# A change to a kernel

A Trainium2 kernel in raw Bass. Each change is traced through the code before it is run; then its result is given, and at the end why.

## The inputs

From the reference program:

~~~python
kernel_name = 'mk_decoder_postln_d1_seqx_r4_9f4146'
~~~

The reference program's inputs, by name, type and shape:

~~~text
x: float32 [8, 512, 256]
ctx_1024: float32 [8, 512, 256]
fside_BxSxS2_0: float32 [8, 512, 512]
L0_attn_wq: float32 [256, 256]
L0_attn_bq: float32 [256]
L0_attn_wk: float32 [256, 256]
L0_attn_bk: float32 [256]
L0_attn_wv: float32 [256, 256]
L0_attn_bv: float32 [256]
L0_attn_wo: float32 [256, 256]
L0_attn_bo: float32 [256]
L0_attn_gamma: float32 [256]
L0_attn_beta: float32 [256]
L0_xattn_Wq: float32 [256, 256]
L0_xattn_bq: float32 [256]
L0_xattn_Wk: float32 [256, 256]
L0_xattn_bk: float32 [256]
L0_xattn_Wv: float32 [256, 256]
L0_xattn_bv: float32 [256]
L0_xattn_beta_risk: float32 []
L0_xattn_beta_prio: float32 []
L0_xattn_beta_impl: float32 []
L0_ffn_router_w: float32 [8, 256]
L0_ffn_w1: float32 [8, 1024, 256]
L0_ffn_b1: float32 [8, 1024]
L0_ffn_w2: float32 [8, 256, 1024]
L0_ffn_b2: float32 [8, 256]
~~~

## The kernel

This version passes the check below. Parts that the changes do not touch are left out, as marked.

~~~python
from contextlib import ExitStack
import concourse.bass as bass
from concourse import mybir
F32 = mybir.dt.float32
BF16 = mybir.dt.bfloat16
FP16 = mybir.dt.float16
I32 = mybir.dt.int32
U32 = mybir.dt.uint32
ALU = mybir.AluOpType
ACT = mybir.ActivationFunctionType
AX = mybir.AxisListType
P = 128
E = 256
ET = E // P
HEADS = 4
HT = 32
G = 16
D = 16
S = 512
NJ = S // P
B = 8
T = B * S
UNITS = T // P
QB = S // P
TERMS = 6
KROWS = TERMS * D
VW = 50
NE = 8
FF = 1024
FC = FF // P
REGION = T + P
XW = E + 2
TILES = (2 * T + NE * (P - 1)) // P + 1
# ... lines 34 to 38 left out
        self.base, self.mul, self.add = base, mul, add
# ... lines 40 to 46 left out
def at(count):
    if not isinstance(count, Count):
        return count
    return count.add if isinstance(count.base, int) else count.base * count.mul + count.add
class Unit:
    def __init__(self, base, off, total=UNITS):
        self.base, self.off, self.total = base, off, total
# ... lines 54 to 60 left out
    def real(self):
        return not self.fixed() or 0 <= self.off < self.total
    def among_first(self, k):
        return self.fixed() and self.off < k
    def first(self):
        return self.among_first(1)
def build_decoder(nc, a, out):
    ctx = ExitStack()
    with ctx:
# ... lines 70 to 77 left out
        x2_dram = nc.dram_tensor("x2_dram", (UNITS, P, E), F32).ap()
        identf = sb("identf", [P, P], F32)
        identb = sb("identb", [P, P], BF16)
        before = sb("before", [P, P], BF16)
        onesb = sb("onesb", [P, P], BF16)
        iota8 = sb("iota8", [P, NE], F32)
        ids = sb("ids", [P, 2], F32)
# ... lines 85 to 90 left out
        bvx = sb("bvx", [P, E], F32)
        betas = sb("betas", [P, 3], F32)
        coef = sb("coef", [P, 2], F32)
        rw = sb("rw", [P, ET, NE], F32)
# ... lines 95 to 109 left out
        bqkv = carve(3 * E, arena1)
        q32 = carve(3 * E, arena1)
        xq = carve(G * TERMS * D // 2, arena1).bitcast(BF16).rearrange("p (g a d) -> p g a d", g=G, a=TERMS)
        xk = carve(G * TERMS * D // 2, arena1).bitcast(BF16).rearrange("p (g a d) -> p g a d", g=G, a=TERMS)
        xv = carve(G * VW // 2, arena1).bitcast(BF16).rearrange("p (g w) -> p g w", g=G)
        xt = carve(4 * E, arena1).rearrange("p (u e t) -> p u e t", u=4, e=ET)
        ct = carve(4 * E, arena1).rearrange("p (u e t) -> p u e t", u=4, e=ET)
# ... lines 117 to 121 left out
        wvx = square(carve(ET * E, arenaf))
        phs = carve(S, arenaf)
        att = carve(S, arenaf)
        p5 = carve(S, arenaf)
# ... lines 126 to 128 left out
        nmx = sb("nmx", [P, 2, 16], F32)
        xm = sb("xm", [P, 3, 16], BF16)
        xmr = sb("xmr", [P, 2, 16], F32)
        mrow = sb("mrow", [P, P], BF16)
# ... lines 133 to 138 left out
        z1 = sb("z1", [P, E], F32)
        st = sb("st", [P, 3, 6], F32)
        mv = sb("mv", [P, 3, 2], F32)
        ve = sb("ve", [P, 3], F32)
        rs = sb("rs", [P, 3], F32)
        x1 = sb("x1", [P, 2, E], F32)
# ... lines 145 to 147 left out
        vx = sb("vx", [P, 2 * QB * E], F32)
        nmx5 = sb("nmx5", [P, 2], F32)
        sum5 = sb("sum5", [P, 2], F32)
        y2 = sb("y2", [P, E], F32)
        pl = sb("pl", [P, 2, 2, XW], F32)
        x2t = sb("x2t", [P, ET, P], F32)
        lg = sb("lg", [P, NE], F32)
# ... lines 155 to 157 left out
        oh = sb("oh", [P, 2, NE], F32)
        chosen = sb("chosen", [P, NE], BF16)
        gate = sb("gate", [P, 3], F32)
        base = sb("base", [P, NE], F32)
        ohb = sb("ohb", [P, 2, NE], F32)
        slotf = sb("slotf", [P, 2], F32)
        slot = sb("slot", [P, 2, 2], U32)
        cnt = sb("cnt", [P, NE], F32)
# ... lines 166 to 193 left out
        fout = arena2[:, 4 * E:8 * E].rearrange("p (u e) -> p u e", u=4)
        pm = ps("pm", [P, 2, S], F32)
        pe_ = ps("pe", [P, 2, S], F32)
        pv = ps("pv", [P, 2, S], F32)
# ... lines 198 to 203 stand in the diff
        s_xt = [sem(f"xt_loaded{g}") for g in range(4)]
        s_xp = [sem(f"x_phi_loaded{g}") for g in range(4)]
        s_pqk = sem("proj_qk_done")
        s_pvv = sem("proj_v_done")
        s_q32 = sem("q32_written")
# ... lines 209 to 212 left out
        s_rep = sem("parts_replicated")
        s_tr = sem("stack_transposed")
        s_stk = sem("stack_written")
        s_vs = [sem(f"values_moved{g}") for g in range(4)]
        s_mxq = sem("max_scores")
        s_red = sem("max_reduced")
        s_xm = sem("max_parts")
        s_mt = sem("max_transposed")
        s_mrow = sem("max_row_written")
# ... lines 222 to 226 left out
        s_vsum = sem("value_bank_read")
# ... lines 228 to 232 left out
        s_l1 = sem("ln1_steps")
        s_l2 = sem("ln2_steps")
        s_rs1 = sem("rstd1")
        s_rs2 = sem("rstd2")
        s_x1 = sem("x1_written")
        s_x1t = sem("x1_transposed")
# ... lines 239 to 243 left out
        s_vt = sem("vx_done")
        s_vte = sem("vx_written")
        s_ph = sem("phi_scaled")
        s_s = sem("cross_scores")
        s_t = sem("cross_max")
        s_e5 = sem("cross_exp")
        s_pt = sem("cross_p_transposed")
        s_pte = sem("cross_pt_written")
        s_pv5 = sem("cross_values")
        s_l5 = sem("ln5_steps")
        s_rs5 = sem("rstd5")
        s_x2 = sem("x2_written")
        s_pl2 = sem("x2_second_copy")
        s_x2d = [sem(f"x2_stored{g}") for g in range(2)]
        s_x2t = sem("x2_transposed")
        s_x2te = sem("x2t_written")
        s_rt = sem("router_done")
        s_rc = sem("choice_steps")
        s_e2 = sem("gate_exp")
        s_pf = sem("prefix_done")
        s_rd = sem("slot_steps")
# ... lines 265 to 289 left out
        loads = [
# ... lines 291 to 293 left out
            (bvx[:], a["bvx"].partition_broadcast(P)), (bqx[:], a["bqx"]), (bkx[:], a["bkx"]),
            (betas[:, 0:1], a["beta_risk"].partition_broadcast(P)),
            (betas[:, 1:2], a["beta_prio"].partition_broadcast(P)),
            (betas[:, 2:3], a["beta_impl"].partition_broadcast(P)),
# ... lines 298 to 304 stand in the diff
            def __init__(self, base, off):
                self.base, self.off, self.looped = base, off, base is not None
        def own(eng, b, most=6):
            copy = eng.alloc_register(f"stage_base{nc.next_id()}")
            eng.reg_mov(copy, b)
            return eng.snap(copy, min_val=1, max_val=most)
        def run(eng, iteration):
            for n in range(-3, 4):
                iteration(stages(Iteration(None, n)), False)
            with eng.Fori(1, 7) as b:
# ... lines 315 to 321 stand in the diff
                iteration(Unit(0, n, TILES))
            with eng.Fori(1, TILES // 4 - 1) as b:
                base = own(eng, b, TILES // 4 - 2)
                for r in range(4):
                    iteration(Unit(base, r, TILES))
            for n in range(TILES - 4, TILES + 1):
                iteration(Unit(0, n, TILES))
        def run_last(eng, iteration):
            for n in range(4):
                iteration(Unit(0, n))
            with eng.Fori(1, UNITS // 4) as b:
                base = own(eng, b, UNITS // 4 - 1)
# ... lines 334 to 337 left out
        def _(sp):
# ... lines 339 to 341 left out
            def load_t(u):
                if not u.real():
                    return
                if not (u.among_first(4)):
                    sp.wait_ge(s_vt, at(u.n - 3))
                sp.dma_start(xt[:, u.r], a["xt"][bass.ds(at(u.n), 1)].rearrange("o p e t -> p (o e) t")).then_inc(s_xt[u.r], 16)
                sp.dma_start(ct[:, u.r], a["ct"][bass.ds(at(u.n), 1)].rearrange("o p e t -> p (o e) t")).then_inc(s_xt[u.r], 16)
            def iteration(st_, _):
                load_t(st_["front"].plus(1))
                i = st_["soft"]
                if i.real():
                    if not (i.among_first(4)):
# ... lines 354 to 369 stand in the diff
                    sp.nop(nofuse=True)
                    if not (u.among_first(4)):
                        sp.wait_ge(s_pv, at(4 * u.n - 12))
                    for hh in range(HEADS):
# ... lines 374 to 378 left out
            sp.wait_ge(s_pv, 4 * UNITS)
# ... lines 380 to 386 left out
            def fetch(t):
# ... lines 388 to 391 left out
                row = sp.value_load(table[0:1, 0, bass.ds(at(t.n), 1)], min_val=0, max_val=NE * REGION)
# ... lines 393 to 411 left out
        def _(pool):
# ... lines 413 to 422 left out
            pool.iota(ids[:], [[1, 2]], base=0, channel_multiplier=2, allow_small_or_imprecise_dtypes=True).then_inc(s_k, 1)
# ... lines 424 to 427 left out
            pool.affine_select(out=before[:], in_=before[:], compare_op=ALU.is_ge, fill=0.0, base=-1,
                               pattern=[[1, P]], channel_multiplier=-1).then_inc(s_k, 1)
            pool.wait_ge(s_w, NLOADS)
            pool.wait_ge(s_k, NCONST)
            def rstd(which, ready, count, done):
# ... lines 433 to 442 stand in the diff
                        pool.wait_ge(s_exp, at(16 * soft.n + k + 1))
                        pool.tensor_tensor(low[:, c0:c0 + S], prob[:, c0:c0 + S], prob_hi[:, 2 * c0 + 1:2 * c0 + 2 * S:2],
                                           ALU.subtract).then_inc(s_lo, 1)
                    if k == 4 and attn.real():
                        pool.wait_ge(s_xp[attn.r], at(32 * attn.b + 32))
                        if not attn.first():
# ... lines 449 to 466 stand in the diff
                pool.indirect_dma_start(sorted_x, bass.IndirectOffsetOnAxis(ap=padto[:, e:e + 1], axis=0),
                                        pad[:], None, bounds_check=NE * REGION + P - 1).then_inc(s_padd, 16)
            pool.dma_start(sorted_x[NE * REGION:NE * REGION + P, :], pad[:]).then_inc(s_padd, 16)
# ... lines 470 to 489 left out
        def _(pe):
# ... lines 491 to 493 left out
            def bank(z, reader, count):
                if z in read:
                    pe.wait_ge(read[z][0], at(read[z][1]))
# ... lines 497 to 508 stand in the diff
                    for e in range(ET):
                        last = nc.tensor.matmul(pz[:, 0, :], xt[:, front.r, e, :], wqkv[:, e, 0:2 * E], start=e == 0, stop=e == ET - 1)
                    last.then_inc(s_pqk, 1)
                if k == 1 and front.real():
                    bank(1, s_q32, 2 * front.n + 2)
                    for e in range(ET):
                        last = nc.tensor.matmul(pz[:, 1, 0:E], xt[:, front.r, e, :], wqkv[:, e, 2 * E:3 * E], start=e == 0, stop=e == ET - 1)
                    last.then_inc(s_pvv, 1)
                if k == 2 and cross.real():
                    pe.wait_ge(s_x1, at(cross.n + 1))
                    bank(0, s_x1te, cross.n + 1)
# ... lines 520 to 525 stand in the diff
                    for e in range(ET):
                        last = nc.tensor.transpose(pz[:, 1, e * P:e * P + P], pl[:, route.r % 2, 0, e * P:e * P + P], identf[:])
                    last.then_inc(s_x2t, 1)
                if k == 4 and cross.real():
                    bank(0, s_qte, cross.n + 1)
                    for m in range(ET):
# ... lines 532 to 602 stand in the diff
                    read[0] = (s_l5, 5 * st_["cross"].plus(-1).n + 2)
                    read[1] = (s_vte, st_["peak"].plus(-1).n + 1)
                for k in range(16):
                    hh, j = divmod(k, NJ)
                    q0 = hh * S
                    if peak.real():
                        if k == 0:
                            pe.wait_ge(s_stk, at(4 * peak.n + 4))
                        if not (peak.first() and k < 2):
                            pe.wait_ge(s_red, at(16 * peak.n + k - 1))
                        nc.tensor.matmul(pm[:, k % 2, :], qs[peak.r][0:KROWS, q0 + j * P:q0 + j * P + P],
                                         ks[peak.r][0:KROWS, q0:q0 + S], start=True, stop=True).then_inc(s_mxq, 1)
                    if soft.real():
                        if k == 0:
                            pe.wait_ge(s_mr[soft.r], at(48 * soft.b + 48))
                        if not (soft.first() and k < 2):
                            pe.wait_ge(s_exp, at(16 * soft.n + k - 1))
                        nc.tensor.matmul(pe_[:, k % 2, :], ks[soft.r][0:KROWS + 3, q0 + j * P:q0 + j * P + P],
                                         qs[soft.r][0:KROWS + 3, q0:q0 + S], start=True, stop=True).then_inc(s_qkt, 1)
                    u = soft if k >= 6 else st_["attn"]
                    if u.real():
                        hv, c = divmod((k - 6) % 16, NJ)
                        if c == 0:
                            pe.wait_ge(s_lo, at(16 * u.n + 4 * hv + 4))
                            if hv == 0:
# ... lines 628 to 633 stand in the diff
                            v = vs[:, u.r, hv, jj * VW:jj * VW + 3 * D + 1]
                            nc.tensor.matmul(dst, prob_hi[:, 2 * p0 + 1:2 * p0 + 2 * P:2], v, start=jj == 0, stop=False)
                            last = nc.tensor.matmul(dst, low[:, p0:p0 + P], v, start=False, stop=jj == NJ - 1)
                        if c == NJ - 1:
# ... lines 638 to 678 left out
        def _(act):
# ... lines 680 to 682 left out
            def stack_evac(n, front, z):
                dst = (qs if n < 2 else ks)[front.r]
                h = n % 2
                act.wait_ge(s_tr, at(4 * front.n + n + 1))
                o = dst[0:KROWS, :].rearrange("p (h g s) -> p g h s", h=HEADS, g=G)[:, 8 * h:8 * h + 8]
                act.activation(o, zb(z)[0:KROWS, :].rearrange("p (g h s) -> p g h s", g=8, h=HEADS), ACT.Copy).then_inc(s_stk, 1)
# ... lines 689 to 703 stand in the diff
                        act.wait_ge(s_tr, at(4 * front.n))
                        act.wait_ge(s_vs[before_.r], at(256 * before_.b + 256))
                    act.activation(xq[:, :, 0, :], q32[:, 0:E].rearrange("p (g d) -> p g d", g=G), ACT.Copy)
                    act.activation(xk[:, :, 0, :], q32[:, E:2 * E].rearrange("p (g d) -> p g d", g=G), ACT.Copy)
                    act.activation(xv[:, :, 0:D], q32[:, 2 * E:3 * E].rearrange("p (g d) -> p g d", g=G), ACT.Copy).then_inc(s_h, 1)
                if k == 3 and cross.real():
                    act.wait_ge(s_x1t, at(cross.n + 1))
# ... lines 711 to 717 stand in the diff
                    act.activation(xv[:, :, D:2 * D], q32[:, 2 * E:3 * E].rearrange("p (g d) -> p g d", g=G), ACT.Copy).then_inc(s_m, 1)
                if k == 4 and route.real():
                    act.wait_ge(s_x2t, at(route.n + 1))
                    if not route.first():
                        act.wait_ge(s_rt, at(route.n))
                    act.activation(x2t[:], pz[:, 1, 0:E].rearrange("p (e t) -> p e t", e=ET), ACT.Copy).then_inc(s_x2te, 1)
# ... lines 724 to 730 left out
                if k == 6 and peak.real():
                    act.wait_ge(s_kt, at(peak.n + 1))
                    if not peak.among_first(8) and peak.r == 0:
                        act.wait_ge(s_s, at(4 * peak.b - 4))
                    par = at(peak.b) % 2
                    for m in range(ET):
# ... lines 737 to 756 stand in the diff
                    v = pz[0:64, 1, :].rearrange("p (h e a s) -> p a e h s", h=HEADS, e=ET, a=2)
# ... lines 758 to 767 stand in the diff
                    act.activation(p5t[:], pz[:, 0, :].rearrange("p (j t) -> p j t", j=QB), ACT.Copy).then_inc(s_pte, 1)
            def iteration(st_, _):
                soft = st_["soft"]
                for k in range(16):
                    if soft.real():
                        hh, j = divmod(k, NJ)
                        c0 = (hh * NJ + j) * S
                        if j == 0 and not soft.first():
                            act.wait_ge(s_pv, at(4 * soft.n - 3 + hh))
                        act.wait_ge(s_qkt, at(16 * soft.n + k + 1))
                        act.activation(prob[:, c0:c0 + S], pe_[:, k % 2, :], ACT.Exp, scale=0.25).then_inc(s_exp, 1)
# ... lines 779 to 805 left out
        def _(dve):
# ... lines 807 to 813 left out
            def groups(t):
                return t.rearrange("p (g d) -> p g d", g=G)
            def stats(src, w, s, n0):
# ... lines 817 to 822 left out
                dve.tensor_scalar(ve[:, w:w + 1], mv[:, w, 1:2], EPS, None, ALU.add).then_inc(s, 1)
            def average(q, u):
                dve.wait_ge(s_pv, at(4 * u.n + 2 * q + 2))
                v = pv[:, q, 0:8 * VW].rearrange("p (a w) -> p a w", w=VW)
                dve.tensor_reduce(psums[:], v[:, :, 0:3 * D].rearrange("p a (t d) -> p a d t", t=3), AX.X, ALU.add)
                dve.reciprocal(prec[:], v[:, :, 3 * D]).then_inc(s_vsum, 1)
                dve.wait_ge(s_vsum, at(2 * u.n + q + 1))
                if q == 0 and not u.first():
                    dve.wait_ge(s_ctr, at(u.n))
# ... lines 832 to 840 stand in the diff
                        old = route.plus(-2)
                        uses = 2 * old.b + old.r // 2
# ... lines 843 to 891 stand in the diff
                        dve.wait_ge(s_e5, at(cross.n))
                    dve.nop(nofuse=True)
                    dve.tensor_tensor_reduce(out=att[:], in0=pz[:, 0, :], in1=phs[:], scale=1.0, scalar=-3.0e38,
# ... lines 895 to 904 stand in the diff
                    dve.wait_ge(s_rc, at(c0 + 2))
                    dve.nop(nofuse=True)
                    dve.max_index(topi[:], top[:], lg[:]).then_inc(s_rc, 1)
                    dve.tensor_tensor(gate[:, 0:1], top[:, 1:2], top[:, 0:1], ALU.subtract).then_inc(s_rc, 1)
                    dve.wait_ge(s_rc, at(c0 + 4))
                    dve.tensor_copy(topf[:], topi[:, 0:2]).then_inc(s_rc, 1)
                    dve.wait_ge(s_rc, at(c0 + 5))
                    for c in range(2):
# ... lines 913 to 926 stand in the diff
                    dve.wait_ge(s_l2, at(c0 + 1))
                    dve.tensor_tensor(z1[:], z1[:], gamma[:], ALU.mult).then_inc(s_l2, 1)
# ... lines 929 to 946 stand in the diff
                    dve.scalar_tensor_tensor(out=y2[:], in0=pz[:, 0, 0:E], scalar=sum5[:, 1:2], in1=x1[:, cross.r % 2, :],
# ... lines 948 to 967 stand in the diff
                        dve.tensor_reduce(nmx[:, peak.r % 2, k:k + 1], pm[:, k % 2, :], AX.X, ALU.max, negate=True).then_inc(s_red, 1)
                    side(k, st_)
            run(dve, iteration)
            dve.wait_ge(s_rd, 7 * UNITS)
            dve.tensor_copy(pad[:, E + 1:E + 2].bitcast(I32), iotap[:, 1:2]).then_inc(s_pad, 1)
            dve.tensor_scalar(padf[:], cnt[:], iotap[:, 0:1], None, ALU.add).then_inc(s_pad, 1)
# ... lines 974 to 1033 left out
            def last(u):
                if u.real():
                    c0 = 4 * u.n
# ... lines 1037 to 1099 left out
~~~

## The check

Each version is built for the chip and then run in the instruction-level simulator with its race detector on. The run must end, and the outputs must be finite and agree with the reference within bounds. A version can fail by a data race, a semaphore race, a deadlock, NaN or inf, wrong values, a read of memory that it has not written, or a refusal by the build. The simulator fills memory that was never written with NaN and refuses most reads of bytes that still belong to an earlier tile.

## Change 1, to the kernel above

~~~diff
--- before.py
+++ after.py
@@ -198,6 +198,11 @@
         pz = ps("pz", [P, 2, S], F32)
         def zb(bank):
             return pz[:, bank, :].bitcast(BF16)
+        VEND = 2 * NJ * VW
+        mrow_t = pv[:, 0, VEND:VEND + P // 2].bitcast(BF16)
+        scores8 = pv[:, 1, VEND:VEND + NE]
+        prefix = pv[:, 1, VEND + NE:VEND + 2 * NE]
+        totals = pv[:, 1, VEND + 2 * NE:VEND + 3 * NE]
         s_w = sem("weights_loaded")
         s_k = sem("constants_made")
         s_c2 = sem("coef_made")
@@ -298,7 +303,8 @@
         ]
         NLOADS = 16 * len(loads)
         NCONST = 16
-        LEADS = dict(front=3, peak=2, row=1, soft=0, attn=-1, cross=-2, route=-3, place=-4)
+        STACKS = [8, 11, 12, 13]
+        LEADS = dict(front=3, peak=2, row=1, soft=0, attn=-1, cross=-2, route=-3)
         def stages(i):
             return {name: Unit(i.base[name] if i.looped else 0, i.off + lead) for name, lead in LEADS.items()}
         class Iteration:
@@ -315,7 +321,7 @@
                 base = {name: own(eng, b) for name in LEADS}
                 for r in range(4):
                     iteration(stages(Iteration(base, r)), r == 0)
-            for n in range(28, 36):
+            for n in range(28, 35):
                 iteration(stages(Iteration(None, n)), n == 28)
         def run_tiles(eng, iteration):
             for n in range(-1, 4):
@@ -354,16 +360,16 @@
                         sp.wait_ge(s_ph, at(i.n - 3))
                     sp.dma_start(xin[:, i.r], a["x"][bass.ds(at(i.n), 1)].rearrange("o t e -> (o t) e")).then_inc(s_xp[i.r], 16)
                     sp.dma_start(phi[:, i.r], a["phi"][bass.ds(at(i.n), 1)].rearrange("o t e -> (o t) e")).then_inc(s_xp[i.r], 16)
+                u = st_["route"]
+                if u.real():
+                    sp.wait_ge(s_x2, at(u.n + 1))
+                    sp.dma_start(x2_dram[bass.ds(at(u.n), 1)].rearrange("o t e -> (o t) e"), pl[:, u.r % 2, 0, 0:E]).then_inc(s_x2d[u.r % 2], 16)
                 u = st_["row"]
                 if u.real():
                     sp.wait_ge(s_mrow, at(u.n + 1))
                     for t in range(3):
                         sp.dma_start(qs[u.r][KROWS + t:KROWS + t + 1, :].rearrange("o (m q) -> o m q", q=P),
                                      mrow[16 * t:16 * t + 16, :]).then_inc(s_mr[u.r], 16)
-                u = st_["route"]
-                if u.real():
-                    sp.wait_ge(s_x2, at(u.n + 1))
-                    sp.dma_start(x2_dram[bass.ds(at(u.n), 1)].rearrange("o t e -> (o t) e"), pl[:, u.r % 2, 0, 0:E]).then_inc(s_x2d[u.r % 2], 16)
                 u = st_["front"]
                 if u.real():
                     sp.wait_ge(s_xv, at(u.n + 1))
@@ -433,10 +439,14 @@
                 pool.wait_ge(ready, at(count))
                 pool.tensor_tensor(rs[:, which:which + 1], ve[:, which:which + 1], half[:], ALU.pow).then_inc(done, 1)
             def iteration(st_, _):
-                soft, attn, route, place = st_["soft"], st_["attn"], st_["route"], st_["place"]
+                soft, attn, route = st_["soft"], st_["attn"], st_["route"]
                 if route.real():
                     rstd(2, s_l5, 5 * route.n + 5, s_rs5)
                 for k in range(16):
+                    if k == 11 and attn.real():
+                        rstd(0, s_l1, 4 * attn.n + 4, s_rs1)
+                    if k == 14 and attn.real():
+                        rstd(1, s_l2, 6 * attn.n + 6, s_rs2)
                     if soft.real():
                         hh, j = divmod(k, NJ)
                         c0 = (hh * NJ + j) * S
@@ -449,18 +459,14 @@
                             pool.wait_ge(s_x1, at(attn.n))
                         pool.tensor_tensor(xb[:, 0, :], xin[:, attn.r, :], bo[:], ALU.add).then_inc(s_xb, 1)
                         pool.tensor_tensor(xb[:, 1, :], xin[:, attn.r, :], beta[:], ALU.add).then_inc(s_xb, 1)
-                    if k == 7 and place.real():
-                        pool.wait_ge(s_rd, at(7 * place.n + 7))
-                        pool.wait_ge(s_pl2, at(place.n + 1))
-                        g = place.r % 2
+                    if k == 13 and route.real():
+                        pool.wait_ge(s_rd, at(7 * route.n + 7))
+                        pool.wait_ge(s_pl2, at(route.n + 1))
+                        g = route.r % 2
                         pool.nop(nofuse=True)
                         for c in range(2):
                             pool.indirect_dma_start(sorted_x, bass.IndirectOffsetOnAxis(ap=slot[:, g, c:c + 1], axis=0),
                                                     pl[:, g, c, :], None, bounds_check=NE * REGION + P - 1).then_inc(s_sc[g], 16)
-                    if k == 14 and attn.real():
-                        rstd(0, s_l1, 4 * attn.n + 4, s_rs1)
-                    if k == 15 and attn.real():
-                        rstd(1, s_l2, 6 * attn.n + 6, s_rs2)
             run(pool, iteration)
             pool.wait_ge(s_pad, 3)
             for e in range(NE):
@@ -497,12 +503,7 @@
                 read[z] = (reader, count)
             def side(k, st_):
                 front, peak, row, attn = st_["front"], st_["peak"], st_["row"], st_["attn"]
-                cross, route, place = st_["cross"], st_["route"], st_["place"]
-                if k == 0 and row.real():
-                    pe.wait_ge(s_xm, at(4 * row.n + 4))
-                    bank(1, s_mrow, row.n + 1)
-                    pe.nop(nofuse=True)
-                    nc.tensor.transpose(zb(1)[0:48, 0:P], xm[:].rearrange("p a b -> p (a b)"), identb[:]).then_inc(s_mt, 1)
+                cross, route = st_["cross"], st_["route"]
                 if k == 0 and front.real():
                     pe.wait_ge(s_xt[front.r], at(32 * front.b + 32))
                     bank(0, s_q32, 2 * front.n + 1)
@@ -520,6 +521,12 @@
                     for e in range(ET):
                         last = nc.tensor.transpose(pz[:, 0, e * P:e * P + P], x1[:, cross.r % 2, e * P:e * P + P], identf[:])
                     last.then_inc(s_x1t, 1)
+                if k == 3 and row.real():
+                    if attn.real():
+                        pe.wait_ge(s_vsum, at(2 * attn.n + 1))
+                    pe.wait_ge(s_xm, at(4 * row.n + 4))
+                    pe.nop(nofuse=True)
+                    nc.tensor.transpose(mrow_t[0:48, :], xm[:].rearrange("p a b -> p (a b)"), identb[:]).then_inc(s_mt, 1)
                 if k == 3 and route.real():
                     pe.wait_ge(s_x2, at(route.n + 1))
                     bank(1, s_x2te, route.n + 1)
@@ -532,71 +539,72 @@
                         for e in range(ET):
                             last = nc.tensor.matmul(pz[:, 0, m * P:m * P + P], wqx[:, e, m * P:m * P + P], x1t[:, e, :], start=e == 0, stop=e == ET - 1)
                     last.then_inc(s_qt, 1)
-                if k == 4 and place.real():
-                    pe.wait_ge(s_rc, at(8 * place.n + 8))
-                    bank(1, s_rd, 7 * place.n + 5)
-                    nc.tensor.matmul(pz[:, 1, 0:NE], before[:], chosen[:], start=True, stop=True)
-                    nc.tensor.matmul(pz[:, 1, NE:2 * NE], onesb[:], chosen[:], start=True, stop=True).then_inc(s_pf, 1)
                 if k == 5 and peak.real():
                     bank(1, s_kte, peak.n + 1)
                     for m in range(ET):
                         for e in range(ET):
                             last = nc.tensor.matmul(pz[:, 1, m * P:m * P + P], wkx[:, e, m * P:m * P + P], ct[:, peak.r, e, :], start=e == 0, stop=e == ET - 1)
                     last.then_inc(s_kt, 1)
-                if 6 <= k < 10 and front.real():
-                    if k == 6:
-                        pe.wait_ge(s_rep, at(front.n + 1))
-                    src = xq if k < 8 else xk
-                    z = k % 2
-                    bank(z, s_stk, 4 * front.n + k - 5)
-                    for t in range(8):
-                        g = 8 * (k % 2) + t
-                        group = 4 * (g % 4) + g // 4
-                        last = nc.tensor.transpose(zb(z)[0:KROWS, t * P:t * P + P], src[:, group].rearrange("p a d -> p (a d)"), identb[:])
-                    last.then_inc(s_tr, 1)
-                if k == 10 and cross.real():
+                if k == 6 and cross.real():
                     pe.wait_ge(s_kte, at(4 * cross.b + 4))
                     bank(0, s_t, 2 * cross.n + 1)
                     par = at(cross.b) % 2
                     for e in range(ET):
                         last = nc.tensor.matmul(pz[:, 0, :], qxt[:, e, :], kx[:, bass.ds(par * (ET * S) + e * S, S)], start=e == 0, stop=e == ET - 1)
                     last.then_inc(s_s, 1)
-                if k == 11 and attn.real():
+                if k == 7 and attn.real():
                     pe.wait_ge(s_c, at(2 * attn.n + 2))
                     bank(1, s_ct, attn.n + 1)
                     pe.nop(nofuse=True)
                     for hh in range(HEADS):
                         last = nc.tensor.transpose(pz[0:64, 1, hh * P:hh * P + P], cx[:, hh * 64:hh * 64 + 64], identf[:])
                     last.then_inc(s_ctr, 1)
-                if k == 12 and route.real():
+                if k == 8 and route.real():
                     pe.wait_ge(s_x2te, at(route.n + 1))
-                    bank(0, s_rc, 8 * route.n + 1)
+                    if attn.real():
+                        pe.wait_ge(s_vsum, at(2 * attn.n + 2))
                     for e in range(ET):
-                        last = nc.tensor.matmul(pz[:, 0, 0:NE], x2t[:, e, :], rw[:, e, :], start=e == 0, stop=e == ET - 1)
+                        last = nc.tensor.matmul(scores8, x2t[:, e, :], rw[:, e, :], start=e == 0, stop=e == ET - 1)
                     last.then_inc(s_rt, 1)
-                if k == 13 and attn.real():
+                if k == 9 and attn.real():
                     bank(1, s_l1, 4 * attn.n + 1)
                     for e in range(ET):
                         last = nc.tensor.matmul(pz[:, 1, 0:E], cxt[:, e, :], wo[:, e, :], start=e == 0, stop=e == ET - 1)
                     last.then_inc(s_o, 1)
-                if k == 14 and cross.real():
+                if k in STACKS and front.real():
+                    n, z = STACKS.index(k), k % 2
+                    if n % 2 == 0:
+                        pe.wait_ge(s_rep, at(2 * front.n + 1 + n // 2))
+                    bank(z, s_stk, 4 * front.n + n + 1)
+                    for t in range(8):
+                        g = 8 * (n % 2) + t
+                        group = 4 * (g % 4) + g // 4
+                        last = nc.tensor.transpose(zb(z)[0:KROWS, t * P:t * P + P], (xq if n < 2 else xk)[:, group].rearrange("p a d -> p (a d)"),
+                                                   identb[:])
+                    last.then_inc(s_tr, 1)
+                if k == 10 and cross.real():
                     pe.wait_ge(s_e5, at(cross.n + 1))
                     bank(0, s_pte, cross.n + 1)
                     for j in range(QB):
                         last = nc.tensor.transpose(pz[:, 0, j * P:j * P + P], p5[:, j * P:j * P + P], identf[:])
                     last.then_inc(s_pt, 1)
-                if k == 15 and peak.real():
-                    bank(1, s_vte, peak.n + 1)
-                    for e in range(ET):
-                        last = nc.tensor.matmul(pz[:, 1, 0:E], ct[:, peak.r, e, :], wvx[:, e, :], start=e == 0, stop=e == ET - 1)
-                    last.then_inc(s_vt, 1)
-                if k == 15 and cross.real():
+                if k == 11 and route.real():
+                    pe.wait_ge(s_rc, at(8 * route.n + 8))
+                    nc.tensor.matmul(prefix, before[:], chosen[:], start=True, stop=True)
+                    nc.tensor.matmul(totals, onesb[:], chosen[:], start=True, stop=True).then_inc(s_pf, 1)
+                if k == 14 and cross.real():
+                    pe.wait_ge(s_pte, at(cross.n + 1))
                     pe.wait_ge(s_vte, at(4 * cross.b + 4))
                     bank(0, s_l5, 5 * cross.n + 2)
                     par = at(cross.b) % 2
                     for j in range(QB):
                         last = nc.tensor.matmul(pz[:, 0, 0:E], p5t[:, j, :], vx[:, bass.ds(par * (QB * E) + j * E, E)], start=j == 0, stop=j == QB - 1)
                     last.then_inc(s_pv5, 1)
+                if k == 15 and peak.real():
+                    bank(1, s_vte, peak.n + 1)
+                    for e in range(ET):
+                        last = nc.tensor.matmul(pz[:, 1, 0:E], ct[:, peak.r, e, :], wvx[:, e, :], start=e == 0, stop=e == ET - 1)
+                    last.then_inc(s_vt, 1)
             def iteration(st_, entry):
                 peak, soft = st_["peak"], st_["soft"]
                 if entry:
@@ -628,6 +636,10 @@
                                 pe.wait_ge(s_vs[u.r], at(256 * u.b + 256))
                             if hv % 2 == 0 and not u.first():
                                 pe.wait_ge(s_vsum, at(2 * u.n + hv // 2 - 1))
+                            if hv == 0 and st_["row"].real():
+                                pe.wait_ge(s_mrow, at(st_["row"].n + 1))
+                            if hv == 2 and st_["route"].real():
+                                pe.wait_ge(s_rd, at(7 * st_["route"].n + 5))
                         dst = pv[:, hv // 2, (hv % 2) * NJ * VW + c * VW:(hv % 2) * NJ * VW + c * VW + 3 * D + 1]
                         for jj in range(NJ):
                             p0 = (hv * NJ + jj) * S + c * P
@@ -689,15 +701,15 @@
             def side(k, st_):
                 front, peak, row, attn = st_["front"], st_["peak"], st_["row"], st_["attn"]
                 cross, route = st_["cross"], st_["route"]
-                if k == 1 and row.real():
+                if k == 4 and row.real():
                     act.wait_ge(s_mt, at(row.n + 1))
                     if not row.first():
                         act.wait_ge(s_mr[row.plus(-1).r], at(48 * row.plus(-1).b + 48))
-                    act.activation(mrow[0:48, :], zb(1)[0:48, 0:P], ACT.Copy).then_inc(s_mrow, 1)
-                if k == 1 and route.real():
+                    act.activation(mrow[0:48, :], mrow_t[0:48, :], ACT.Copy).then_inc(s_mrow, 1)
+                if k == 3 and route.real():
                     act.wait_ge(s_x2, at(route.n + 1))
                     act.activation(pl[:, route.r % 2, 1, 0:E], pl[:, route.r % 2, 0, 0:E], ACT.Copy).then_inc(s_pl2, 1)
-                if k == 2 and front.real():
+                if k == 3 and front.real():
                     act.wait_ge(s_q32, at(2 * front.n + 2))
                     if not front.first():
                         before_ = front.plus(-1)
@@ -711,7 +723,7 @@
                     if not cross.first():
                         act.wait_ge(s_qt, at(cross.n))
                     act.activation(x1t[:], pz[:, 0, 0:E].rearrange("p (e t) -> p e t", e=ET), ACT.Copy).then_inc(s_x1te, 1)
-                if k == 4 and front.real():
+                if k == 5 and front.real():
                     act.wait_ge(s_r, at(front.n + 1))
                     act.activation(xq[:, :, 3, :], q32[:, 0:E].rearrange("p (g d) -> p g d", g=G), ACT.Copy)
                     act.activation(xk[:, :, 1, :], q32[:, E:2 * E].rearrange("p (g d) -> p g d", g=G), ACT.Copy)
@@ -737,20 +749,14 @@
                         last = act.activation(kx[:, bass.ds(par * (ET * S) + m * S + peak.r * P, P)], pz[:, 1, m * P:m * P + P],
                                               ACT.Identity, bias=bkx[:, m:m + 1])
                     last.then_inc(s_kte, 1)
-                if 7 <= k < 11 and front.real():
-                    stack_evac(k - 7, front, (k - 7) % 2)
-                if k == 8 and cross.real():
+                if k - 1 in STACKS and front.real():
+                    stack_evac(STACKS.index(k - 1), front, (k - 1) % 2)
+                if k == 1 and cross.real():
                     act.wait_ge(s_xp[cross.r], at(32 * cross.b + 32))
                     if not cross.first():
                         act.wait_ge(s_t, at(2 * cross.n - 1))
                     act.activation(phs[:], phi[:, cross.r, :], ACT.Copy, scale=coef[:, 1:2]).then_inc(s_ph, 1)
-                if k == 11 and cross.real():
-                    act.wait_ge(s_t, at(2 * cross.n + 2))
-                    if not cross.first():
-                        act.wait_ge(s_pt, at(cross.n))
-                        act.wait_ge(s_l5, at(5 * cross.n - 3))
-                    act.activation(p5[:], att[:], ACT.Exp, bias=nmx5[:, 1:2], scale=1.0 / 16, accum_out=sum5[:, 0:1]).then_inc(s_e5, 1)
-                if k == 12 and attn.real():
+                if k == 8 and attn.real():
                     act.wait_ge(s_ctr, at(attn.n + 1))
                     if not attn.first():
                         act.wait_ge(s_o, at(attn.n))
@@ -758,10 +764,16 @@
                     for par in range(2):
                         last = act.activation(cxt[64 * par:64 * par + 64].rearrange("p e (h s) -> p e h s", h=HEADS), v[:, par], ACT.Copy)
                     last.then_inc(s_ct, 1)
-                if k == 14 and route.real():
+                if k == 8 and cross.real():
+                    act.wait_ge(s_t, at(2 * cross.n + 2))
+                    if not cross.first():
+                        act.wait_ge(s_pt, at(cross.n))
+                        act.wait_ge(s_l5, at(5 * cross.n - 3))
+                    act.activation(p5[:], att[:], ACT.Exp, bias=nmx5[:, 1:2], scale=1.0 / 16, accum_out=sum5[:, 0:1]).then_inc(s_e5, 1)
+                if k == 9 and route.real():
                     act.wait_ge(s_rc, at(8 * route.n + 4))
                     act.activation(gate[:, 1:2], gate[:, 0:1], ACT.Exp).then_inc(s_e2, 1)
-                if k == 15 and cross.real():
+                if k == 11 and cross.real():
                     act.wait_ge(s_pt, at(cross.n + 1))
                     if not cross.first():
                         act.wait_ge(s_pv5, at(cross.n))
@@ -832,9 +844,37 @@
                 dve.tensor_tensor(cx[:, q * P:q * P + P].rearrange("p (a d) -> p a d", d=D), psums[:],
                                   prec[:].unsqueeze(2).to_broadcast([P, 8, D]), ALU.mult).then_inc(s_c, 1)
             def side(k, st_):
-                front, peak, soft, attn = st_["front"], st_["peak"], st_["soft"], st_["attn"]
-                cross, route, place = st_["cross"], st_["route"], st_["place"]
-                if k == 0 and route.real():
+                front, peak, row, soft, attn = st_["front"], st_["peak"], st_["row"], st_["soft"], st_["attn"]
+                cross, route = st_["cross"], st_["route"]
+                if k == 0 and row.real():
+                    dve.wait_ge(s_vt, at(row.n + 1))
+                    par = at(row.b) % 2
+                    dve.tensor_tensor(vx[:, bass.ds(par * (QB * E) + row.r * E, E)], pz[:, 1, 0:E], bvx[:], ALU.add).then_inc(s_vte, 1)
+                if k == 0 and cross.real():
+                    dve.wait_ge(s_rs2, at(cross.n + 1))
+                    if not cross.among_first(2):
+                        dve.wait_ge(s_x1t, at(cross.n - 1))
+                    dve.tensor_scalar(x1[:, cross.r % 2, :], z1[:], mv[:, 1, 0:1], rs[:, 1:2], ALU.subtract, ALU.mult).then_inc(s_x1, 1)
+                if k == 1 and front.real():
+                    dve.wait_ge(s_pqk, at(front.n + 1))
+                    dve.tensor_tensor(q32[:, 0:2 * E], pz[:, 0, :], bqkv[:, 0:2 * E], ALU.add).then_inc(s_q32, 1)
+                if k == 1 and row.real():
+                    c0 = 4 * row.n
+                    m = nmx[:, row.r % 2, :]
+                    dve.wait_ge(s_red, at(16 * row.n + 16))
+                    if not row.first():
+                        dve.wait_ge(s_mt, at(row.n))
+                    dve.tensor_copy(xm[:, 0, :], m).then_inc(s_xm, 1)
+                    dve.wait_ge(s_xm, at(c0 + 1))
+                    dve.tensor_tensor(xmr[:, 0, :], m, xm[:, 0, :], ALU.subtract).then_inc(s_xm, 1)
+                    dve.wait_ge(s_xm, at(c0 + 2))
+                    dve.tensor_copy(xm[:, 1, :], xmr[:, 0, :]).then_inc(s_xm, 1)
+                    dve.wait_ge(s_xm, at(c0 + 3))
+                    dve.tensor_tensor(xm[:, 2, :], xmr[:, 0, :], xm[:, 1, :], ALU.subtract).then_inc(s_xm, 1)
+                if k == 2 and front.real():
+                    dve.wait_ge(s_pvv, at(front.n + 1))
+                    dve.tensor_tensor(q32[:, 2 * E:3 * E], pz[:, 1, 0:E], bqkv[:, 2 * E:3 * E], ALU.add).then_inc(s_q32, 1)
+                if k == 2 and route.real():
                     g = route.r % 2
                     dve.wait_ge(s_rs5, at(route.n + 1))
                     if not (route.among_first(2)):
@@ -843,49 +883,18 @@
                         dve.wait_ge(s_x2d[g], at(16 * uses + 16))
                         dve.wait_ge(s_sc[g], at(32 * uses + 32))
                     dve.tensor_scalar(pl[:, g, 0, 0:E], y2[:], mv[:, 2, 0:1], rs[:, 2:3], ALU.subtract, ALU.mult).then_inc(s_x2, 1)
-                if k == 1 and front.real():
-                    dve.wait_ge(s_pqk, at(front.n + 1))
-                    dve.tensor_tensor(q32[:, 0:2 * E], pz[:, 0, :], bqkv[:, 0:2 * E], ALU.add).then_inc(s_q32, 1)
-                if k == 1 and front.real():
-                    dve.wait_ge(s_pvv, at(front.n + 1))
-                    dve.tensor_tensor(q32[:, 2 * E:3 * E], pz[:, 1, 0:E], bqkv[:, 2 * E:3 * E], ALU.add).then_inc(s_q32, 1)
-                if k == 3 and front.real():
+                if k == 4 and front.real():
                     dve.wait_ge(s_h, at(front.n + 1))
                     for t, h in ((0, xq[:, :, 0, :]), (1, xk[:, :, 0, :]), (2, xv[:, :, 0:D])):
                         q = groups(q32[:, t * E:t * E + E])
                         last = dve.tensor_tensor(q, q, h, ALU.subtract)
                     last.then_inc(s_r, 1)
-                if k == 5 and place.real():
-                    g = place.r % 2
-                    c0 = 7 * place.n
-                    dve.wait_ge(s_e2, at(place.n + 1))
-                    dve.tensor_scalar(gate[:, 2:3], gate[:, 1:2], 1.0, None, ALU.add).then_inc(s_rd, 1)
-                    dve.wait_ge(s_pf, at(place.n + 1))
-                    dve.tensor_tensor(base[:], pz[:, 1, 0:NE], cnt[:], ALU.add).then_inc(s_rd, 1)
-                    dve.wait_ge(s_rd, at(c0 + 2))
-                    dve.reciprocal(pl[:, g, 0, E:E + 1], gate[:, 2:3]).then_inc(s_rd, 1)
-                    for c in range(2):
-                        last = dve.tensor_tensor_reduce(out=ohb[:, c, :], in0=oh[:, c, :], in1=base[:], scale=1.0, scalar=0.0,
-                                                        op0=ALU.mult, op1=ALU.add, accum_out=slotf[:, c:c + 1])
-                    last.then_inc(s_rd, 1)
-                    dve.tensor_tensor(cnt[:], cnt[:], pz[:, 1, NE:2 * NE], ALU.add).then_inc(s_rd, 1)
-                    dve.wait_ge(s_rd, at(c0 + 5))
-                    dve.tensor_copy(slot[:, g, :], slotf[:])
-                    dve.tensor_tensor(pl[:, g, 1, E:E + 1], gate[:, 1:2], pl[:, g, 0, E:E + 1], ALU.mult).then_inc(s_rd, 1)
-                    dve.tensor_copy(pl[:, g, :, E + 1].bitcast(I32), ids[:]).then_inc(s_rd, 1)
-                    dve.tensor_scalar(ids[:], ids[:], 2.0 * P, None, ALU.add)
-                if k == 5 and front.real():
+                if k == 6 and attn.real():
+                    average(1, attn)
+                if k == 6 and front.real():
                     dve.wait_ge(s_m, at(front.n + 1))
                     dve.tensor_tensor(xv[:, :, 2 * D:3 * D], groups(q32[:, 2 * E:3 * E]), xv[:, :, D:2 * D], ALU.subtract).then_inc(s_xv, 1)
-                    dve.tensor_tensor(xq[:, :, 5, :], groups(q32[:, 0:E]), xq[:, :, 3, :], ALU.subtract)
-                    dve.tensor_tensor(xk[:, :, 2, :], groups(q32[:, E:2 * E]), xk[:, :, 1, :], ALU.subtract)
-                    dve.tensor_copy(xq[:, :, 1:3, :], xq[:, :, 0:1, :].to_broadcast([P, G, 2, D]))
-                    dve.tensor_copy(xq[:, :, 4, :], xq[:, :, 3, :])
-                    dve.tensor_copy(xk[:, :, 3:5, :], xk[:, :, 0:2, :])
-                    dve.tensor_copy(xk[:, :, 5, :], xk[:, :, 0, :]).then_inc(s_rep, 1)
-                if k == 6 and attn.real():
-                    average(1, attn)
-                if k == 10 and cross.real():
+                if k == 7 and cross.real():
                     dve.wait_ge(s_s, at(cross.n + 1))
                     dve.wait_ge(s_ph, at(cross.n + 1))
                     if not cross.first():
@@ -895,10 +904,14 @@
                                              op0=ALU.add, op1=ALU.max, accum_out=nmx5[:, 0:1]).then_inc(s_t, 1)
                     dve.wait_ge(s_t, at(2 * cross.n + 1))
                     dve.tensor_scalar(nmx5[:, 1:2], nmx5[:, 0:1], -1.0 / 16, None, ALU.mult).then_inc(s_t, 1)
-                if k == 12 and route.real():
+                if k == 7 and front.real():
+                    dve.tensor_tensor(xq[:, :, 5, :], groups(q32[:, 0:E]), xq[:, :, 3, :], ALU.subtract)
+                    dve.tensor_copy(xq[:, :, 1:3, :], xq[:, :, 0:1, :].to_broadcast([P, G, 2, D]))
+                    dve.tensor_copy(xq[:, :, 4, :], xq[:, :, 3, :]).then_inc(s_rep, 1)
+                if k == 8 and route.real():
                     c0 = 8 * route.n
                     dve.wait_ge(s_rt, at(route.n + 1))
-                    dve.tensor_copy(lg[:], pz[:, 0, 0:NE]).then_inc(s_rc, 1)
+                    dve.tensor_copy(lg[:], scores8).then_inc(s_rc, 1)
                     dve.wait_ge(s_rc, at(c0 + 1))
                     dve.nop(nofuse=True)
                     dve.max(top[:], lg[:]).then_inc(s_rc, 1)
@@ -913,14 +926,35 @@
                         dve.tensor_scalar(oh[:, c, :], iota8[:], topf[:, c:c + 1], None, ALU.is_equal).then_inc(s_rc, 1)
                     dve.wait_ge(s_rc, at(c0 + 7))
                     dve.tensor_tensor(chosen[:], oh[:, 0, :], oh[:, 1, :], ALU.add).then_inc(s_rc, 1)
-                if k == 14 and soft.real():
-                    average(0, soft)
-                if k == 14 and attn.real():
+                if k == 9 and front.real():
+                    dve.tensor_tensor(xk[:, :, 2, :], groups(q32[:, E:2 * E]), xk[:, :, 1, :], ALU.subtract)
+                    dve.tensor_copy(xk[:, :, 3:5, :], xk[:, :, 0:2, :])
+                    dve.tensor_copy(xk[:, :, 5, :], xk[:, :, 0, :]).then_inc(s_rep, 1)
+                if k == 10 and attn.real():
                     dve.wait_ge(s_o, at(attn.n + 1))
                     dve.wait_ge(s_xb, at(2 * attn.n + 2))
                     dve.tensor_tensor(y1[:], pz[:, 1, 0:E], xb[:, 0, :], ALU.add).then_inc(s_l1, 1)
                     stats(y1[:], 0, s_l1, 4 * attn.n + 1)
-                if k == 15 and attn.real():
+                if k == 12 and route.real():
+                    g = route.r % 2
+                    c0 = 7 * route.n
+                    dve.wait_ge(s_e2, at(route.n + 1))
+                    dve.tensor_scalar(gate[:, 2:3], gate[:, 1:2], 1.0, None, ALU.add).then_inc(s_rd, 1)
+                    dve.wait_ge(s_pf, at(route.n + 1))
+                    dve.tensor_tensor(base[:], prefix, cnt[:], ALU.add).then_inc(s_rd, 1)
+                    dve.wait_ge(s_rd, at(c0 + 2))
+                    dve.reciprocal(pl[:, g, 0, E:E + 1], gate[:, 2:3]).then_inc(s_rd, 1)
+                    for c in range(2):
+                        last = dve.tensor_tensor_reduce(out=ohb[:, c, :], in0=oh[:, c, :], in1=base[:], scale=1.0, scalar=0.0,
+                                                        op0=ALU.mult, op1=ALU.add, accum_out=slotf[:, c:c + 1])
+                    last.then_inc(s_rd, 1)
+                    dve.tensor_tensor(cnt[:], cnt[:], totals, ALU.add).then_inc(s_rd, 1)
+                    dve.wait_ge(s_rd, at(c0 + 5))
+                    dve.tensor_copy(slot[:, g, :], slotf[:])
+                    dve.tensor_tensor(pl[:, g, 1, E:E + 1], gate[:, 1:2], pl[:, g, 0, E:E + 1], ALU.mult).then_inc(s_rd, 1)
+                    dve.tensor_copy(pl[:, g, :, E + 1].bitcast(I32), ids[:]).then_inc(s_rd, 1)
+                    dve.tensor_scalar(ids[:], ids[:], 2.0 * P, None, ALU.add)
+                if k == 13 and attn.real():
                     c0 = 6 * attn.n
                     dve.wait_ge(s_rs1, at(attn.n + 1))
                     dve.tensor_scalar(z1[:], y1[:], mv[:, 0, 0:1], rs[:, 0:1], ALU.subtract, ALU.mult).then_inc(s_l2, 1)
@@ -929,18 +963,11 @@
                     dve.wait_ge(s_l2, at(c0 + 2))
                     dve.tensor_tensor(z1[:], z1[:], xb[:, 1, :], ALU.add).then_inc(s_l2, 1)
                     stats(z1[:], 1, s_l2, c0 + 3)
-                if k == 15 and peak.real():
-                    dve.wait_ge(s_vt, at(peak.n + 1))
-                    par = at(peak.b) % 2
-                    dve.tensor_tensor(vx[:, bass.ds(par * (QB * E) + peak.r * E, E)], pz[:, 1, 0:E], bvx[:], ALU.add).then_inc(s_vte, 1)
-                if k == 15 and cross.real():
+                if k == 14 and soft.real():
+                    average(0, soft)
+                if k == 14 and cross.real():
                     dve.wait_ge(s_e5, at(cross.n + 1))
                     dve.reciprocal(sum5[:, 1:2], sum5[:, 0:1]).then_inc(s_l5, 1)
-                if k == 15 and attn.real():
-                    dve.wait_ge(s_rs2, at(attn.n + 1))
-                    if not (attn.among_first(2)):
-                        dve.wait_ge(s_x1t, at(attn.n - 1))
-                    dve.tensor_scalar(x1[:, attn.r % 2, :], z1[:], mv[:, 1, 0:1], rs[:, 1:2], ALU.subtract, ALU.mult).then_inc(s_x1, 1)
                 if k == 15 and cross.real():
                     dve.wait_ge(s_l5, at(5 * cross.n + 1))
                     dve.wait_ge(s_pv5, at(cross.n + 1))
@@ -948,20 +975,7 @@
                                              op0=ALU.mult, op1=ALU.add).then_inc(s_l5, 1)
                     stats(y2[:], 2, s_l5, 5 * cross.n + 2)
             def iteration(st_, _):
-                row, peak = st_["row"], st_["peak"]
-                if row.real():
-                    c0 = 4 * row.n
-                    m = nmx[:, row.r % 2, :]
-                    dve.wait_ge(s_red, at(16 * row.n + 16))
-                    if not row.first():
-                        dve.wait_ge(s_mt, at(row.n))
-                    dve.tensor_copy(xm[:, 0, :], m).then_inc(s_xm, 1)
-                    dve.wait_ge(s_xm, at(c0 + 1))
-                    dve.tensor_tensor(xmr[:, 0, :], m, xm[:, 0, :], ALU.subtract).then_inc(s_xm, 1)
-                    dve.wait_ge(s_xm, at(c0 + 2))
-                    dve.tensor_copy(xm[:, 1, :], xmr[:, 0, :]).then_inc(s_xm, 1)
-                    dve.wait_ge(s_xm, at(c0 + 3))
-                    dve.tensor_tensor(xm[:, 2, :], xmr[:, 0, :], xm[:, 1, :], ALU.subtract).then_inc(s_xm, 1)
+                peak = st_["peak"]
                 for k in range(16):
                     if peak.real():
                         dve.wait_ge(s_mxq, at(16 * peak.n + k + 1))
~~~

### Trace

1. Hunks in order.
- PSUM: views `mrow_t` (`pv` bank 0), `scores8`, `prefix`, `totals` (`pv` bank 1).
- `STACKS = [8, 11, 12, 13]`; the `place` stage is dropped; the tail is `range(28, 35)`.
- SP: the `x2_dram` store moves ahead of the row copies.
- Pool: `rstd` at k=11 and 14; scatters at k=13 for `route`.
- PE: all side jobs are rescheduled over `pz`; three jobs move to `pv`; PV gains waits on `s_mrow` and `s_rd`.
- ACT: slots move; evacuation at `k - 1 in STACKS`.
- DVE: `s_rep` rises twice per unit; `vx` and `x1` move to k=0 of the next iteration, `xm` to k=1, slot work to `route` k=12.

2. Shapes. `VEND` = 2*4*50 = 400. `mrow_t` takes fp32 columns 400..463, which is 128 bf16, starting at byte 1600. `scores8` is 400..407, `prefix` 408..415, `totals` 416..423. All fit in 512 columns. PV's destination columns end before 350+49, below 400. The transpose has bf16 input and bf16 output, [128,48] to [48,128], which is legal. Readers are ACT and DVE only, both allowed on PSUM. No SBUF is added.

3. Does a `start` in `pv` clear the bits of an open PV group? By the Trainium skill's PSUM page, `first_mm` clears the whole bank for its quadrants. Bank 0 is written for `soft` at k=6..13; bank 1 at k=14, 15 and then 0..5 for `attn`. Each c group opens and closes inside one k. The row transpose is at k=3, scores at k=8, prefix and totals at k=11, all outside open groups. Both scores matmuls are adjacent. No partial sum is lost.

4. Bank 0 collisions. `average(0)` of unit u reads after `s_pv`, with `s_vsum` 2u+1 as its mark; the transpose waits `s_vsum, 2*attn.n + 1`. ACT reads `mrow_t` at k=4, and PV at k=6 waits `s_mrow, row.n + 1`. That wait sits under `u.real()`. At i=-1 row=0 is real but soft=-1 is not. Can row 1's transpose at i=0 overtake ACT's read for row 0? At i=0 k=0 soft=0 is real, and PE waits `s_mr[0] >= 48`; SP issues those copies only after `s_mrow >= 1`. Ordered.

5. Bank 1 collisions. Scores wait `s_vsum, 2*attn.n + 2`, the end of `average(1)`. At i=33 attn=32 is not real, but PE already waited for unit 31 at i=32 with route=29. Prefix waits `s_rc` 8n+8, past the `lg` copy at 8n+1. DVE reads `totals` at `s_rd` 7n+5, and PV hv=2 at k=14 waits exactly that. At i=32 soft is not real, so that wait is skipped, yet PV writes nothing more. The scores of the next route then need `s_x2te`, through `s_x2`, which DVE raises after its `totals` read in its FIFO. This closes.

6. `pz` bookkeeping. Bank 0 order: k=0 q32, 2 x1te, 4 qte, 6 t, 8 stack, 10 pte, 12 stack, 14 l5. Bank 1: 1, 3, 5, 7, 9, 11, 13, 15, ending with vte. Loop entry sets `s_l5` 5*cross(-1)+2 and `s_vte` of peak-1; these are still the last users. For the stacks, z = 0,1,0,1 and ACT evacuates at k = 9, 12, 13, 14 with z = (k-1)%2 = 0,1,0,1. Counts are 4f+1..4f+4. Each agrees.

7. Did a data wait vanish along with a bank wait? At k=14 the previous bank 0 reader is now `s_stk`, not `s_pte`; the added `pe.wait_ge(s_pte, at(cross.n + 1))` covers `p5t`. k=4 gets `s_x1te`, k=6 gets `s_qte`, k=9 gets `s_ct` as previous reader. `x2t` has its explicit wait.

8. Is `xk` complete for stacks 2 and 3? `s_rep` reaches 2f+1 after `xq` at k=7 and 2f+2 after `xk` at k=9. Stack n=0 waits 2f+1, n=2 waits 2f+2; n=1 and 3 follow on PE. For f=0: 1 and 2; f=31: 63 and 64. `s_m` was waited at k=6. Overwriting is guarded by `s_tr, 4*front.n` in ACT k=3.

9. Moved state. `x1` is made for cross=i-2 after `s_rs2` cross+1, which Pool raised at k=14 one iteration earlier. `z1` and `mv[:,1]` are rewritten only at k=13. `x1` slot reuse waits `s_x1t, cross.n - 1`. Pool's `xb` waits `s_x1, attn.n`, met by this k=0. `vx` for row=4b+3 lands at i=4b+2 k=0, and cross=4b waits `s_vte` 4b+4 at k=14 of that iteration. Slot b's older batch ended at cross 4b-5, two iterations before row 4b writes, and DVE waited its `s_pv5`.

10. Router. `gate[:,0]` is read by ACT before DVE's `s_e2` wait; `chosen` is reused after `s_pf`. The scatter waits `s_rd` 7n+7 and `s_pl2`. Slot g is rewritten only after `s_x2d[g]` and `s_sc[g]`. Last route: i=34 gives 31, so `s_rd` ends at 7*32 = 224 as the tail requires.

11. Deadlock. With DVE held in side k, reduce k is done, so PE can pass main k+2; ACT has the same slack. DVE 0 needs PE 15 and Pool 14 of the previous iteration. PE 3 needs DVE 1 and 2. PE 8 needs DVE 6 and 7, ACT 4. PE 10 needs ACT 8 and 9; ACT 8 needs DVE 7. PE 11 needs DVE 8 and 10. PE 12 needs ACT 11 and DVE 9. PE 13 needs ACT 12. PE 14 needs ACT 13 and DVE 12. PE 15 needs ACT 14. DVE 12 needs ACT 9 and PE 11. None points forward beyond the slack.

12. Could Pool starve PV? Pool at k=11 waits DVE 10 with 11 low values done; PE 10 needs 8. At k=13 it waits DVE 12, with 13 done; PE 14 needs 12. At k=14 it waits DVE 13, with 14 done. Enough each time.

13. SP now waits `s_x2` (DVE 2), then `s_mrow` (ACT 4), then `s_xv` (DVE 6), matching production order. ACT 3 and 4 wait only for copies of the previous iteration; PE k=0 needs `s_mr` from the previous iteration too. No cycle appears.

14. Phase-two loads into the arenas stand in left-out lines; the printed tail ends one iteration sooner than before.

15. Forecast: the riskiest access is the row transpose and evacuation in PV's bank 0, closed by `s_vsum` 2n+1 before and `s_mrow` after, with `s_mr` covering the first trip. Nothing found fails; the version should pass.

Verdict before the run: it passes the check (chance of passing: 87 in 100).

### Result

The version passed the check.

## Why change 1 passed

A near version failed with a data race:

~~~text
PsumBankConflict: PSUM bank conflict (core 0): PE WRITE(p_pv) and the earlier Activation READ(p_pv) both use PSUM bank 4, partitions 0-31, and nothing orders them: the earlier instruction is Activation instruction #44 and engine PE is only synchronized with Activation instructions through #43.
Prior Instruction I-7445 : ACT Activation wait:S[s_max_rows_moved0]>=48 out=[dt.bfloat16@b_mrow_set:[[128, 48], [1, 128]]] in=[dt.bfloat16@p_pv_set+800:[[2048, 48], [1, 128]], 0, 1, 0] func=ActivationFunctionType.Copy  update:S[s_max_row_written]++1
[cut]
~~~

From that version to this one (the hunks that bear on the fault; 5 others are left out):

~~~diff
--- before.py
+++ after.py
@@ -523,6 +523,6 @@
                     last.then_inc(s_x1t, 1)
                 if k == 3 and row.real():
-                    if not row.first():
-                        pe.wait_ge(s_mrow, at(row.n))
+                    if attn.real():
+                        pe.wait_ge(s_vsum, at(2 * attn.n + 1))
                     pe.wait_ge(s_xm, at(4 * row.n + 4))
                     pe.nop(nofuse=True)
@@ -639,4 +637,8 @@
                             if hv % 2 == 0 and not u.first():
                                 pe.wait_ge(s_vsum, at(2 * u.n + hv // 2 - 1))
+                            if hv == 0 and st_["row"].real():
+                                pe.wait_ge(s_mrow, at(st_["row"].n + 1))
+                            if hv == 2 and st_["route"].real():
+                                pe.wait_ge(s_rd, at(7 * st_["route"].n + 5))
                         dst = pv[:, hv // 2, (hv % 2) * NJ * VW + c * VW:(hv % 2) * NJ * VW + c * VW + 3 * D + 1]
                         for jj in range(NJ):
~~~

The tightest place is `pv` bank 0, which now holds both PV's results and `mrow_t`. ACT copies the row out at k=4, and PE's PV matmuls for hv=0 start at k=6. The line that keeps them apart is `pe.wait_ge(s_mrow, at(st_["row"].n + 1))`.

The near version lacked it. Its message has ACT reading `p_pv_set+800`, column 400 of bank 4, after a wait for `s_max_rows_moved0` at 48. That value fits row 1 in iteration i=0. The PE write is not printed in full; it is likely the first PV matmul of unit 0. The near version's row transpose does not fit, since it waited `s_mrow, at(row.n)`. Different columns did not help: the checker's message counts bank and partitions, and the Trainium skill's PSUM page gives the same bank-by-quadrant rule.

On the other side, `pe.wait_ge(s_vsum, at(2 * attn.n + 1))` holds the transpose until DVE's `average(0, ...)` has read the bank. The removed `s_mrow` wait is covered by PV's wait, and on the first trip by `s_mr[0]` at 48. In bank 1, `s_vsum` at 2n+2 precedes the scores and `s_rd` at 7n+5 precedes hv=2. No run shows those waits removed one at a time.

On a chip. No chip run of this version is shown, and a pass in the simulator leaves that open.

The trace in hindsight. The forecast was right. Step 4 decided it, with step 5 for bank 1.
Step 1 is false in "all side jobs are rescheduled": PE's jobs at k=0 and 1 for `front`, k=2 and 4 for `cross`, k=3 for `route`, and k=5 and 15 for `peak` keep their slots. Step 6 lists the slots rightly, so nothing rests on it.
Step 12 is false in "with 13 done": the scatter stands after the `low` subtraction of k=13, so 14 are done. PE at k=14 needs 12, so the conclusion stands.
Step 13 is false as worded in "ACT 3 and 4 wait only for copies of the previous iteration": they also wait `s_q32` and `s_x1t`, and `s_mt` and `s_x2t`. Those come from PE and DVE jobs at k=1 to 3, so no cycle follows.
Step 11 left out PE's new `s_mrow` wait at k=6, which needs ACT 4; it closes too.
Step 14 rested on left-out lines. The result settles the deadlock and arena doubts for the simulator.

To carry over. When a small result moves into spare columns of a PSUM bank that another engine's job already uses, check the ordering by bank and quadrant in both directions: the old readers before the new write, and the new reader before the next old write, first trip included.
